# A change to a kernel

A Trainium2 kernel in raw Bass. Each change is traced through the code before it is run; then its result is given, and at the end why.

## The kernel

This version passes the check below. Parts that the changes do not touch are left out, as marked.

~~~python
from contextlib import ExitStack
import concourse.bass as bass
from concourse import mybir
F32 = mybir.dt.float32
F32R = mybir.dt.float32r
BF16 = mybir.dt.bfloat16
I8 = mybir.dt.int8
U8 = mybir.dt.uint8
I32 = mybir.dt.int32
ALU = mybir.AluOpType
ACT = mybir.ActivationFunctionType
AX = mybir.AxisListType
P = 128
# ... lines 14 to 17 left out
ROUND_MAGIC = 1.5 * 2.0 ** 23
RSQRT_MAGIC = float(0x5F3759DF)
NORM_OPS = 13
# ... lines 21 to 23 left out
def positive(value):
    return value > 0 if isinstance(value, int) else True
def build_program(nc, x, ctx_t, ctx_n, row_mask, wq, wk, wv, wo, bo, gate, ffn_up, ffn_b1, ffn_down, ffn_b2,
                  w_int8, w_scale, q_bias, out):
    S, B, D = x.shape
    KT = D // P
    C = ctx_n.shape[1]
    CP = C + C % 2
    JT = 3
    CJ = C // JT
# ... lines 34 to 38 left out
    HID = ffn_up.shape[3]
    MT = HID // P
# ... lines 41 to 43 left out
    GB = 4
    NG = B // GB
# ... lines 46 to 49 left out
    with ExitStack() as ctx:
        def sb(name, shape, dt=F32, stack=ctx):
            return stack.enter_context(nc.sbuf_tensor(name, shape, dt))
        def sem(name):
            return ctx.enter_context(nc.semaphore(name))
        bank = [ctx.enter_context(nc.psum_tensor(f"bank{i}", [P, 512], F32)) for i in range(8)]
        bank_b = bank[7][:, :].bitcast(BF16)
        heads_bank = [bank[6], bank[7]]
        x_all = sb("x_all", [S, B, D])
        ident = sb("ident", [P, P])
        ident_b = sb("ident_b", [P, P], BF16)
        bo_row = sb("bo_row", [S, D])
        xn_t = sb("xn_t", [P, KT, B, S])
        class Norm:
            def __init__(self, name, n):
                self.stats = sb(f"{name}_stats", [S, n, 6])
                self.moments = sb(f"{name}_moments", [S, n, 2])
# ... lines 67 to 71 left out
                self.step = sem(f"{name}_step")
        norm1, norm2, norm3, norm4 = Norm("norm1", B), Norm("norm2", 1), Norm("norm3", GB), Norm("norm4", B)
        b1_col = sb("b1_col", [P, 3, MT])
# ... lines 75 to 78 left out
        gate_rep = sb("gate_rep", [P, KT, P])
        mask_words = sb("mask_words", [S, B // 4], I32)
        mask_u8 = mask_words[:, :].bitcast(U8)
        mask_bias = sb("mask_bias", [S, B])
        neg_max = sb("neg_max", [S, 4])
        row_sum = sb("row_sum", [S, 4])
        row_rcp = sb("row_rcp", [S, 4])
        xn = [sb(f"xn{i}", [S, D]) for i in range(2)]
        wi_words = sb("wi_words", [P, KT, D // 4], I32)
        wi_raw = wi_words[:, :, :].rearrange("p k n -> p (k n)").bitcast(I8)
        ws_row = sb("ws_row", [S, 2, D])
        qb_row = sb("qb_row", [S, 2, D])
        stage = [sb(f"stage{i}", [P, 2048]) for i in range(2)]
        up_hi, up_lo, down_hi, down_lo = {}, {}, {}, {}
        def ffn_weights(e, stack):
            up_hi[e] = sb(f"up_hi{e}", [P, KT, HID], F32R, stack)
            up_lo[e] = sb(f"up_lo{e}", [P, KT, HID], F32R, stack)
            down_hi[e] = sb(f"down_hi{e}", [P, MT, D], F32R, stack)
            down_lo[e] = sb(f"down_lo{e}", [P, MT, D], F32R, stack)
        ffn_weights(SHARED, ctx)
        with ExitStack() as attn:
            wq_sb = sb("wq_sb", [P, KT, INNER], F32, attn)
            wo_sb = sb("wo_sb", [P, H // 2, D], F32, attn)
            wk_hi, wk_lo = (sb(f"wk_{n}", [P, KT, INNER], F32R, attn) for n in ("hi", "lo"))
            wv_hi, wv_lo = (sb(f"wv_{n}", [P, KT, INNER], F32R, attn) for n in ("hi", "lo"))
            ctx_raw = sb("ctx_raw", [P, KT, CP], F32, attn)
            ctx_hi, ctx_lo = (sb(f"ctx_{n}", [P, KT, CP], F32R, attn) for n in ("hi", "lo"))
            k_stack = [sb(f"k_stack{c}", [P, HH, CP], F32R, attn) for c in range(2)]
            q_parts = [sb(f"q_parts{c}", [P, 2, 2, PAIRS, S], F32R, attn) for c in range(2)]
            v_sb = [sb(f"v{c}", [CJ, JT, 512], F32, attn) for c in range(2)]
            probs = [sb(f"probs{i}", [S, C], F32, attn) for i in range(4)]
            probs_t = [sb(f"probs_t{i}", [CJ, JT, S], F32, attn) for i in range(2)]
            heads_t = sb("heads_t", [P, PAIRS, S], F32, attn)
        ring_more = [sb(f"ring_more{i}", [P, JT * D + KT * CP]) for i in range(2)]
        ring = [stage[0][:, :], stage[1][:, :], ring_more[0][:, :], ring_more[1][:, :]]
        ring_n = [r[0:CJ, 0:JT * D].rearrange("p (j d) -> p j d", j=JT) for r in ring]
        ring_t = [r[:, JT * D:JT * D + KT * CP].rearrange("p (k c) -> p k c", k=KT) for r in ring]
        with ExitStack() as ffn:
            ffn_weights(EXPERT0, ffn)
            ffn_weights(EXPERT1, ffn)
            xs_hi, xs_lo = ([sb(f"xs_{n}{e}", [P, KT, GT], F32R, ffn) for e in range(3)] for n in ("hi", "lo"))
            not_one = sb("not_one", [P, GT], F32, ffn)
            hid = [sb(f"hid{i}", [P, GT], F32, ffn) for i in range(2)]
            hid_hi, hid_lo = ([sb(f"hid_{n}{i}", [P, GT], F32R, ffn) for i in range(3)] for n in ("hi", "lo"))
            y_t = sb("y_t", [P, KT, GT], F32, ffn)
            xn += [sb(f"xn{i}", [S, D], F32, ffn) for i in range(2, GB)]
        work = sb("work", [P, 3 * 1024])
        xq_t = [work[:, i * 256:i * 256 + KT * S].rearrange("p (k s) -> p k s", k=KT) for i in range(2)]
        energy = [work[0:S, 512 + 384 * i:512 + 384 * i + C] for i in range(2)]
        attn_p = [work[0:S, 1280 + 384 * i:1280 + 384 * i + C] for i in range(2)]
        attn_t = [work[0:CJ, 2048 + 384 * i:2048 + 384 * i + JT * S].rearrange("p (j s) -> p j s", j=JT)
                  for i in range(2)]
        extreme = sb("extreme", [S, 2, B])
        abs_row = sb("abs_row", [S, 1])
        abs_all = sb("abs_all", [S, 1])
        x_scale_rcp = sb("x_scale_rcp", [S, 1])
        x_scale = sb("x_scale", [S, 1])
        wi = sb("wi", [P, KT, D], BF16)
        normal = [stage[b // 8][0:S, (b % 8) * D:(b % 8 + 1) * D] for b in range(B)]
        ratio = [work[0:S, GB * D * i:GB * D * (i + 1)] for i in range(2)]
        xi = work[0:S, 2 * GB * D:5 * GB * D // 2].bitcast(BF16).rearrange("s (g d) -> s g d", g=GB)
        xi_t = sb("xi_t", [P, 2 * GB, S], BF16)
        result = [r[0:S, 0:GB * D] for r in ring_more]
        x_loaded = [sem(f"x_loaded{i}") for i in range(2)]
        small_loaded = sem("small_loaded")
        wq_loaded = sem("wq_loaded")
        wo_loaded = sem("wo_loaded")
        stage_loaded = [sem(f"stage_loaded{i}") for i in range(2)]
# ... lines 147 to 155 left out
        xn_t_ready = [sem(f"xn_t_ready{i}") for i in range(3)]
# ... lines 157 to 174 left out
        not_one_ready = sem("not_one_ready")
# ... lines 176 to 185 left out
        ring_n_loaded = [sem(f"ring_n_loaded{i}") for i in range(4)]
        ring_t_loaded = [sem(f"ring_t_loaded{i}") for i in range(4)]
        energy_ready = sem("energy_ready")
        masked_ready = sem("masked_ready")
        neg_ready = sem("neg_ready")
        p2_ready = sem("p2_ready")
        p2_turned = sem("p2_turned")
        p2_t_ready = sem("p2_t_ready")
        rcp2_ready = sem("rcp2_ready")
        mix_ready = sem("mix_ready")
        x2_added = sem("x2_added")
# ... lines 197 to 199 left out
        extreme_step = sem("extreme_step")
        normal_ready = sem("normal_ready")
        mask_ready = sem("mask_ready")
# ... lines 203 to 205 left out
        query_ready = sem("query_ready")
# ... lines 207 to 211 left out
        bias_added = sem("bias_added")
        result_ready = sem("result_ready")
        out_stored = [sem(f"out_stored{i}") for i in range(2)]
        block = ctx.enter_context(nc.Block())
# ... lines 216 to 222 stand in the diff
            return 5 * f + k + 1
        def split_unit(first, project, u, c, s):
            if s == 0:
                return None if first and c == 0 else (u, HH - 1, c)
            return (u + 1, s - 1, 1 - c) if project else None
        def halves(b, last):
            return [(0, 2 * b, True, b), (1, 2 * b + 1, not last, b + 1)]
# ... lines 230 to 234 left out
        def _(eng):
            eng.dma_start(x_all[:, 0:GB, :], x[:, 0:GB, :]).then_inc(x_loaded[0], 16)
            def load_matrix(i):
                if i >= 2:
                    eng.wait_ge(weights_split, i - 1)
                eng.dma_start(stage[i % 2][:, :], MATRICES[i][0].rearrange("p a b -> p (a b)")) \
# ... lines 241 to 244 left out
            eng.dma_start(ctx_raw[:, :, 0:C], ctx_t[0]).then_inc(ctx_loaded, 16)
            load_matrix(1)
            eng.dma_start(x_all[:, GB:B, :], x[:, GB:B, :]).then_inc(x_loaded[1], 16)
            eng.dma_start(wo_sb[:, :, :], wo).then_inc(wo_loaded, 16)
            eng.wait_ge(ctx_split, 1)
            eng.dma_start(ctx_raw[:, :, 0:C], ctx_t[1]).then_inc(ctx_loaded, 16)
# ... lines 251 to 256 left out
            def batch(b):
# ... lines 258 to 260 left out
                eng.dma_start(ctx_raw[:, :, 0:C], ctx_t[b + 2]).then_inc(ctx_loaded, 16)
# ... lines 262 to 274 left out
            def load_ring_n(b, r):
                eng.dma_start(ring_n[r], ctx_n[b].rearrange("(j p) d -> p j d", j=JT)).then_inc(ring_n_loaded[r], 16)
            def load_ring_t(b, r):
                eng.dma_start(ring_t[r][:, :, 0:C], ctx_t[b]).then_inc(ring_t_loaded[r], 16)
# ... lines 279 to 282 left out
            with eng.Fori(1, B // 4) as q:
                for r in range(4):
                    eng.wait_ge(energy_ready, 4 * q + r - 3)
                    load_ring_t(4 * q + r, r)
                    eng.wait_ge(mix_ready, 4 * q + r - 3)
# ... lines 288 to 294 left out
            for i in range(2):
                eng.wait_ge(out_stored[i], 16 * NG)
        @block.gpsimd
        def _(eng):
            eng.memset(ctx_raw[:, :, C:CP], 0.0).then_inc(consts, 1)
            eng.memset(ident[:, :], 0.0).then_inc(pool_step, 1)
# ... lines 301 to 306 left out
            def add_bo(b):
                eng.wait_ge(xn_ready[0], b + 1)
                eng.tensor_tensor(x_all[:, b, :], x_all[:, b, :], bo_row[:, :], ALU.add).then_inc(bo_added, 1)
            def batch(b, last=False):
                for c, u, project, _ in halves(b, last):
                    for s in range(HH):
# ... lines 313 to 316 left out
                        eng.tensor_tensor(probs[r][:, :], probs[r][:, :], row_rcp[:, r:r + 1].broadcast_to([S, C]),
                                          ALU.mult).then_inc(probs_ready, 1)
# ... lines 319 to 325 left out
            eng.partition_all_reduce(abs_all[:, :], abs_row[:, :], S, bass.bass_isa.ReduceOp.max).then_inc(all_max, 1)
            eng.wait_ge(normal_ready, B)
            for i in range(NG):
                for j in range(2):
                    xc = x_all[:, GB * i + 2 * j:GB * i + 2 * j + 2, :]
                    eng.tensor_tensor(xc, xc, qb_row[:, :, :], ALU.add).then_inc(bias_added, 1)
            for i in range(NG):
                for j in range(2):
# ... lines 334 to 336 left out
                    eng.tensor_tensor(half, half, x_all[:, GB * i + 2 * j:GB * i + 2 * j + 2, :]
                                      .rearrange("s a d -> s (a d)"), ALU.add).then_inc(result_ready, 1)
        @block.scalar
        def _(eng):
# ... lines 341 to 358 left out
            def tokens_out(which, b, psum):
                eng.wait_ge(xn_turned[which], b + 1)
                eng.activation(xn_t[:, :, b, :], psum[:, 0:KT * S].rearrange("p (k s) -> p k s", k=KT), ACT.Copy) \
                   .then_inc(xn_t_ready[which], 1)
# ... lines 363 to 384 left out
            def probs_out(g):
                eng.wait_ge(turned_ready, g + 1)
                eng.activation(probs_t[1][:, :, :], bank[5][0:CJ, 0:JT * S].rearrange("p (j s) -> p j s", j=JT),
                               ACT.Copy).then_inc(probs_t_ready[1], 1)
            def batch(b, first=False, last=False):
                for c, u, project, _ in halves(b, last):
                    for s in range(HH):
# ... lines 392 to 403 left out
                        eng.activation(probs[r][:, :], bank[2 + s % 2][0:S, 0:C], ACT.Exp,
                                       bias=neg_max[:, r:r + 1], accum_out=row_sum[:, r:r + 1]) \
# ... lines 406 to 409 left out
            tokens_out(0, 0, heads_bank[0])
# ... lines 411 to 415 left out
            with eng.Fori(1, B - 1) as b:
                batch(b)
            batch(B - 1, last=True)
            probs_out(B * H - 1)
            heads_out(2 * B - 1, 1)
            tokens_out(1, B - 1, heads_bank[0])
            def group_out(g):
                for i in range(2):
                    eng.wait_ge(xn_turned[2], 2 * g + i + 1)
                    for j in range(2):
                        o = eng.activation(xn_t[:, :, GB * g + 2 * i + j, :],
# ... lines 427 to 442 stand in the diff
                for k in range(KT):
# ... lines 444 to 488 stand in the diff
                               ACT.Copy).then_inc(xi_t_ready, 1)
            eng.wait_ge(scale_step, 4)
            eng.wait_ge(normal_ready, B)
            for i in range(NG):
                if i >= 2:
                    eng.wait_ge(clip_ready, i - 1)
                src = stage[i // 2][0:S, (i % 2) * GB * D:(i % 2 + 1) * GB * D]
                eng.activation(ratio[i % 2], src, ACT.Copy, scale=x_scale_rcp[:, 0:1]).then_inc(ratio_ready, 1)
                if i >= 1:
                    xi_out(i - 1)
            xi_out(NG - 1)
        @block.vector
        def _(eng):
            def split_matrix_lo(i):
                _, hi, lo = MATRICES[i]
                eng.wait_ge(weights_hi, i + 1)
                eng.tensor_tensor(lo[:, :, :].rearrange("p a b -> p (a b)"), stage[i % 2][:, :],
# ... lines 506 to 518 left out
            def norm_stats(norm, j, b):
                eng.bn_stats(norm.stats[:, j, :], x_all[:, b, :]).then_inc(norm.step, 1)
            def norm_moments(norm, j):
                eng.bn_aggr(norm.moments[:, j, :], norm.stats[:, j, :]).then_inc(norm.step, 1)
            def norm_op(norm, base, i, cols, scale=None):
                var, half, term, bits, rstd = (t[:, cols] for t in (norm.var, norm.half, norm.term, norm.bits,
                                                                    norm.rstd))
                if i != 1:
                    eng.wait_ge(norm.step, base + i)
# ... lines 528 to 533 left out
                elif i == 3:
                    o = eng.tensor_scalar(bits, bits, -1.0, RSQRT_MAGIC, ALU.mult, ALU.add)
                elif i == NORM_OPS:
                    o = eng.tensor_scalar(rstd, rstd, scale, None, ALU.mult)
                elif i % 3 == 1:
                    o = eng.tensor_tensor(term, rstd, rstd, ALU.mult)
                elif i % 3 == 2:
                    o = eng.tensor_tensor(term, term, half, ALU.mult)
                else:
                    o = eng.scalar_tensor_tensor(out=rstd, in0=term, scalar=1.5, in1=rstd, op0=ALU.add, op1=ALU.mult)
                o.then_inc(norm.step, 1)
            def norm_batches(norm, base, first, n, scale=None):
                for b in range(first, first + n):
                    norm_stats(norm, b, b)
                eng.wait_ge(norm.step, base + n)
                for b in range(first, first + n):
                    norm_moments(norm, b)
                for i in range(NORM_OPS):
                    norm_op(norm, base + 2 * n, i, slice(first, first + n))
                eng.wait_ge(norm.step, base + 2 * n + NORM_OPS)
            def normalise(which, norm, b, j, dest):
                return eng.tensor_scalar(dest[:, :], x_all[:, b, :], norm.moments[:, j, 0:1],
                                         norm.rstd[:, bass.ds(j, 1)], ALU.subtract, ALU.mult) \
                          .then_inc(xn_ready[which], 1)
            eng.wait_ge(x_loaded[0], 16)
            norm_batches(norm1, 0, 0, GB)
            normalise(0, norm1, 0, 0, xn[0])
            split_ctx(0)
            split_matrix_lo(0)
            def unit_lo(f, k, cf):
                eng.wait_ge(hi_ready, hi_count(f, k))
                if k == Q_UNIT:
                    ps = bank[0][:, 0:PAIRS * S].rearrange("p (a s) -> p a s", a=PAIRS)
                    for e in range(2):
                        rows = slice(DH * e, DH * e + DH)
                        q = eng.scalar_tensor_tensor(out=q_parts[cf][rows, e, 1], in0=ps[rows], scalar=SCALE,
                                                     in1=q_parts[cf][rows, e, 0].bitcast(F32),
                                                     op0=ALU.mult, op1=ALU.subtract)
# ... lines 572 to 579 left out
            def rcp(g, r):
                eng.wait_ge(exp_ready, g + 1)
                eng.reciprocal(row_rcp[:, r:r + 1], row_sum[:, r:r + 1]).then_inc(rcp_ready, 1)
# ... lines 583 to 590 left out
            def batch(b, first=False, last=False):
                for c, u, project, bf in halves(b, last):
                    for s in range(HH):
# ... lines 594 to 600 left out
                        eng.tensor_reduce(neg_max[:, n % 4:n % 4 + 1], bank[2 + s % 2][0:S, 0:C], AX.X, ALU.max,
                                          negate=True).then_inc(max_ready, 1)
# ... lines 603 to 619 left out
            def norm2_waits(b, c, s):
                if (c, s) == (0, WO_STEP + 2):
                    eng.wait_ge(x_added, 2 * b + 2)
                if (c, s) == (0, WO_STEP + 3):
                    eng.wait_ge(norm2.step, (2 + NORM_OPS) * b + 1)
            def norm2_steps(b, c, s):
# ... lines 626 to 633 left out
                if c == 1 and s == 5:
                    eng.wait_ge(norm2.step, base + 2 + NORM_OPS)
# ... lines 636 to 656 left out
            eng.tensor_tensor(b2_col[:, :], b2_part[:, 0, :], b2_part[:, 1, :], ALU.add).then_inc(gate_step, 1)
            eng.wait_ge(gate_step, 2)
            eng.tensor_tensor(b2_col[:, :], b2_col[:, :], b2_part[:, 2, :], ALU.add).then_inc(gate_step, 1)
            eng.tensor_copy(gate_rep[:, :, :], gate_diff[:, :].rearrange("p (k a) -> p k a", a=1)
                            .broadcast_to([P, KT, P])).then_inc(gate_step, 1)
            eng.tensor_scalar(mask_bias[:, :], mask_u8, 1.0, NEG_BIG, ALU.subtract, ALU.mult).then_inc(mask_ready, 1)
            def split_shared(g):
                src = xn_t[:, :, bass.ds(GB * g, GB), :].rearrange("p k b s -> p k (b s)")
                eng.tensor_copy(xs_hi[SHARED][:, :, :], src).then_inc(xs_step, 1)
# ... lines 666 to 674 stand in the diff
                    for k in range(KT):
                        o = eng.tensor_tensor(part[EXPERT0][:, k, :], part[SHARED][:, k, :].bitcast(F32),
                                              not_one[:, :], ALU.mult)
                    o.then_inc(xs_step if part is xs_hi else xs_ready, 1)
            def mask_expert1(g):
                eng.wait_ge(xs_ready, 3 * g + 2)
                for part in (xs_hi, xs_lo):
# ... lines 682 to 691 stand in the diff
                    eng.tensor_tensor(hid_lo[n % 3][:, :], hid[n % 2][:, :], hid_hi[n % 3][:, :].bitcast(F32),
                                      ALU.subtract).then_inc(hid_ready, 1)
# ... lines 694 to 725 stand in the diff
            def y_update(g):
                for i in range(2):
                    eng.wait_ge(y_turned, 2 * g + i + 1)
                    xg = x_all[:, bass.ds(GB * g + 2 * i, 2), :]
                    eng.tensor_tensor(xg, xg, bank[6 + i][0:S, :].rearrange("s (b d) -> s b d", b=2), ALU.add) \
# ... lines 731 to 736 stand in the diff
            with eng.Fori(1, NG - 1) as g:
# ... lines 738 to 791 stand in the diff
            eng.wait_ge(norm4.step, 2 * B)
            eng.wait_ge(extreme_step, 2 * B)
            for e in range(2):
                eng.tensor_tensor(extreme[:, e, :], extreme[:, e, :], norm4.moments[:, :, 0], ALU.subtract) \
                   .then_inc(extreme_step, 1)
            for i in range(NORM_OPS):
                norm_op(norm4, 2 * B, i, slice(0, B))
            eng.wait_ge(norm4.step, 2 * B + NORM_OPS)
            eng.wait_ge(extreme_step, 2 * B + 2)
            for e in range(2):
                eng.tensor_tensor(extreme[:, e, :], extreme[:, e, :], norm4.rstd[:, :], ALU.mult) \
                   .then_inc(extreme_step, 1)
            eng.wait_ge(extreme_step, 2 * B + 4)
            eng.tensor_reduce(abs_row[:, :], extreme[:, :, :], AX.XY, ALU.max, apply_absolute_value=True) \
               .then_inc(scale_step, 1)
            eng.tensor_copy(wi[:, :, :].rearrange("p k n -> p (k n)"), wi_raw).then_inc(scale_step, 1)
            for b in range(B):
                eng.tensor_scalar(normal[b], x_all[:, b, :], norm4.moments[:, b, 0:1], norm4.rstd[:, b:b + 1],
                                  ALU.subtract, ALU.mult).then_inc(normal_ready, 1)
            eng.wait_ge(all_max, 1)
            eng.tensor_scalar(x_scale[:, :], abs_all[:, :], 1.0 / QMAX, QUANT_EPS, ALU.mult, ALU.max) \
               .then_inc(scale_step, 1)
            eng.wait_ge(scale_step, 3)
            eng.reciprocal(x_scale_rcp[:, :], x_scale[:, :]).then_inc(scale_step, 1)
            def rescale(i):
                if i >= 2:
                    eng.wait_ge(out_stored[i % 2], 32 * (i // 2))
                for j in range(2):
                    eng.wait_ge(acc_ready, 2 * i + j + 1)
                    eng.scalar_tensor_tensor(out=result[i % 2][:, 2 * D * j:2 * D * j + 2 * D],
                                             in0=bank[2 * (i % 2) + j][0:S, :], scalar=x_scale[:, 0:1],
                                             in1=ws_row[:, :, :].rearrange("s a d -> s (a d)"),
                                             op0=ALU.mult, op1=ALU.mult).then_inc(scaled_ready, 1)
            for i in range(NG):
                eng.wait_ge(ratio_ready, i + 1)
                eng.tensor_scalar(ratio[i % 2], ratio[i % 2], QMAX, -QMAX - 1.0, ALU.min, ALU.max) \
                   .then_inc(clipped, 1)
                eng.wait_ge(clipped, i + 1)
                if i >= 1:
                    eng.wait_ge(xi_turned, i)
                eng.tensor_scalar(xi.rearrange("s g d -> s (g d)"), ratio[i % 2], ROUND_MAGIC, ROUND_MAGIC,
                                  ALU.add, ALU.subtract).then_inc(clip_ready, 1)
                if i >= 1:
                    rescale(i - 1)
            rescale(NG - 1)
        @block.tensor
        def _(eng):
            def turn_tokens(which, b, psum):
                eng.wait_ge(xn_ready[which], b + 1)
                for k in range(KT):
                    t = eng.transpose(psum[:, k * S:(k + 1) * S], xn[which][:, k * P:(k + 1) * P], ident[0:S, 0:S])
                t.then_inc(xn_turned[which], 1)
            def unit(f, k, cf, bf):
                if positive(unit_count(f, k) - 1):
                    eng.wait_ge(proj_used[k % 2], unit_count(f, k) - 1)
                if k == Q_UNIT:
                    if cf == 0:
                        eng.wait_ge(xn_t_ready[0], bf + 1)
# ... lines 850 to 854 left out
                else:
# ... lines 856 to 858 left out
                    for kt in range(KT):
                        if k < V_UNIT:
# ... lines 861 to 863 left out
                            dest = bank[k % 2][:, 0:CP]
                        else:
# ... lines 866 to 868 left out
                            dest = bank[k % 2][0:CJ, :]
# ... lines 870 to 890 left out
            def mix_values(g, u, c, s, tokens_turned=None):
                if s == 0:
# ... lines 893 to 896 left out
                    if c == 0 and positive(u - 2):
                        eng.wait_ge(xn_t_ready[1], tokens_turned)
                    if c == 1:
                        eng.wait_ge(xn_t_ready[0], tokens_turned)
# ... lines 901 to 946 left out
            with eng.Fori(1, B - 1) as b:
                batch(b)
            batch(B - 1, last=True)
# ... lines 950 to 956 left out
            turn_tokens(1, B - 1, heads_bank[0])
            def gate_difference(g):
                for k in range(KT):
                    m = eng.matmul(bank[5][:, 0:GT], gate_rep[:, k, :],
                                   xn_t[:, k, bass.ds(GB * g, GB), :].rearrange("p b s -> p (b s)"),
# ... lines 962 to 967 stand in the diff
                        for k in range(KT):
                            t = eng.transpose(bank[6 + i][0:S, j * D + k * P:j * D + (k + 1) * P],
                                              y_t[:, k, (2 * i + j) * S:(2 * i + j + 1) * S], ident[:, :])
                    t.then_inc(y_turned, 1)
            def down(g, n):
                e, m = divmod(n, MT)
                eng.wait_ge(hid_ready, STAGES * g + n + 1)
                if n == 0 and positive(g):
# ... lines 976 to 978 left out
                for k in range(KT):
                    w = [t[e][:, m, k * P:(k + 1) * P] for t in (down_hi, down_lo)]
                    for i, (wp, ap) in enumerate(split_products((w, (hid_hi[n % 3][:, :], hid_lo[n % 3][:, :])))):
                        mm = eng.matmul(bank[3 + k][:, 0:GT], wp, ap, start=(n == 0 and i == 0),
# ... lines 983 to 985 left out
            def turn_group(g):
                eng.wait_ge(y_added, 2 * g + 2)
                for i in range(2):
                    eng.wait_ge(xn_ready[2], GB * g + 2 * i + 2)
                    for j in range(2):
                        for k in range(KT):
                            a = KT * j + k
# ... lines 993 to 998 stand in the diff
                    if m == 0:
                        eng.wait_ge(xs_ready, 3 * g + e + 1)
                        if isinstance(g, int) and g == 0:
                            eng.wait_ge(weights_split, 3 + 2 * e)
                    if positive(STAGES * g + n - 2):
                        eng.wait_ge(relu_ready, STAGES * g + n - 2)
                    i = 0
                    for k in range(KT):
                        w = [t[e][:, k, m * P:(m + 1) * P] for t in (up_hi, up_lo)]
                        for wp, ap in split_products((w, (xs_hi[e][:, k, :], xs_lo[e][:, k, :]))):
# ... lines 1009 to 1020 stand in the diff
                down(g, STAGES - 1)
            eng.wait_ge(xn_t_ready[1], B)
            eng.wait_ge(gate_step, 4)
            gate_difference(0)
            feed_forward(0, first=True)
            with eng.Fori(1, NG - 1) as g:
                feed_forward(g)
# ... lines 1028 to 1074 stand in the diff
                    eng.wait_ge(xi_t_ready, i)
                for a in range(KT * GB):
                    j, k = divmod(a, KT)
                    m = eng.transpose(bank_b[:, a * S:(a + 1) * S], xi[:, j, k * P:(k + 1) * P], ident_b[0:S, 0:S])
# ... lines 1079 to 1081 left out
                for h in range(2):
                    if i >= 2:
                        eng.wait_ge(scaled_ready, 2 * (i - 2) + h + 1)
                    for j in range(2):
                        for k in range(KT):
                            m = eng.matmul(bank[2 * (i % 2) + h][0:S, j * D:(j + 1) * D],
# ... lines 1088 to 1134 left out
~~~

## The check

Each version is built for the chip and then run in the instruction-level simulator with its race detector on. The run must end, and the outputs must be finite and agree with the reference within bounds. A version can fail by a data race, a semaphore race, a deadlock, NaN or inf, wrong values, a read of memory that it has not written, or a refusal by the build. The simulator fills memory that was never written with NaN and refuses most reads of bytes that still belong to an earlier tile.

## Change 1, to the kernel above

~~~diff
--- before.py
+++ after.py
@@ -216,7 +216,13 @@
         Q_UNIT, K_UNIT, V_UNIT = 0, 1, 5
         WO_STEP = 4
         NORM_STEP = 6
-        GATE_STAGE, TURN_GROUP_STAGE = 12, 14
+        TURN_Y_STAGE, UPDATE_STAGE, STATS_STAGE, MOMENTS_STAGE, RSTD_STAGE, NORMAL_STAGE = 1, 2, 3, 4, 5, 8
+        GATE_STAGE, TURN_GROUP_STAGE = 7, 9
+        ATTEND_STAGES = (11, 14, 17, 19)
+        def attending(n, step):
+            return [j for j, start in enumerate(ATTEND_STAGES) if start + step == n]
+        def attention_banks(j, tail):
+            return (bank[2 + j % 2], bank[4 + j % 2], bank[6 + j % 2]) if tail else (bank[5], bank[6], bank[7])
         def unit_count(f, k):
             return 4 * f + k // 2 + 1
         def hi_count(f, k):
@@ -427,16 +433,46 @@
                                            bank[6 + i][:, j * KT * S:(j + 1) * KT * S]
                                            .rearrange("p (k s) -> p k s", k=KT), ACT.Copy)
                     o.then_inc(xn_t_ready[2], 1)
+            def query(t, j):
+                eng.activation(xq_t[j % 2], xn_t[:, :, t, :], ACT.Copy).then_inc(query_ready, 1)
+            def masked(t, j, tail=False):
+                eng.wait_ge(energy_ready, t + 1)
+                before = t - 1 if tail else t
+                if positive(before):
+                    eng.wait_ge(p2_ready, before)
+                eng.activation(energy[j % 2], attention_banks(j, tail)[0][0:S, 0:C], ACT.Identity,
+                               bias=mask_bias[:, bass.ds(t, 1)]).then_inc(masked_ready, 1)
+            def soft(t, j):
+                eng.wait_ge(neg_ready, t + 1)
+                eng.activation(attn_p[j % 2], energy[j % 2], ACT.Exp, bias=neg_max[:, j:j + 1],
+                               accum_out=row_sum[:, j:j + 1]).then_inc(p2_ready, 1)
+            def attn_out(t, j, tail=False):
+                eng.wait_ge(p2_turned, t + 1)
+                eng.activation(attn_t[j % 2], attention_banks(j, tail)[1][0:CJ, 0:JT * S]
+                               .rearrange("p (j s) -> p j s", j=JT), ACT.Copy).then_inc(p2_t_ready, 1)
             def relus(g, first=False):
+                t0 = GB * (g - 1)
                 for n in range(STAGES):
                     e, m = divmod(n, MT)
+                    if not first:
+                        if n == TURN_GROUP_STAGE + 1:
+                            group_out(g - 1)
+                        for j in attending(n, 1):
+                            masked(t0 + j, j)
+                        for j in attending(n, 3):
+                            attn_out(t0 + j, j)
+                        if n == ATTEND_STAGES[0] - 1:
+                            eng.wait_ge(xn_t_ready[2], 2 * g)
                     eng.wait_ge(up_ready, STAGES * g + n + 1)
                     if positive(STAGES * g + n - 1):
                         eng.wait_ge(hid_ready, STAGES * g + n - 1)
                     eng.activation(hid[n % 2][:, :], bank[n % 3][:, 0:GT], ACT.Relu, bias=b1_col[:, e, m:m + 1]) \
                        .then_inc(relu_ready, 1)
-                    if n == TURN_GROUP_STAGE and not first:
-                        group_out(g - 1)
+                    if not first:
+                        for j in attending(n, 1):
+                            soft(t0 + j, j)
+                        for j in attending(n, -1):
+                            query(t0 + j, j)
                 eng.wait_ge(down_ready, g + 1)
                 if not first:
                     eng.wait_ge(y_turned, 2 * g)
@@ -444,45 +480,23 @@
                     eng.activation(y_t[:, k, :], bank[3 + k][:, 0:GT], ACT.Identity, bias=b2_col[:, k:k + 1]) \
                        .then_inc(y_ready, 1)
             eng.wait_ge(gate_step, 4)
+            eng.wait_ge(mask_ready, 1)
             relus(0, first=True)
             with eng.Fori(1, NG) as g:
                 relus(g)
             group_out(NG - 1)
-            eng.wait_ge(mask_ready, 1)
-            def query(t, r):
-                eng.activation(xq_t[r % 2], xn_t[:, :, t, :], ACT.Copy).then_inc(query_ready, 1)
-            def masked(t, r):
-                eng.wait_ge(energy_ready, t + 1)
-                if positive(t - 1):
-                    eng.wait_ge(p2_ready, t - 1)
-                eng.activation(energy[r % 2], bank[2 + r % 2][0:S, 0:C], ACT.Identity,
-                               bias=mask_bias[:, bass.ds(t, 1)]).then_inc(masked_ready, 1)
-            def soft(t, r):
-                eng.wait_ge(neg_ready, t + 1)
-                eng.activation(attn_p[r % 2], energy[r % 2], ACT.Exp, bias=neg_max[:, r:r + 1],
-                               accum_out=row_sum[:, r:r + 1]).then_inc(p2_ready, 1)
-            def attn_out(t, r):
-                eng.wait_ge(p2_turned, t + 1)
-                eng.activation(attn_t[r % 2], bank[4 + r % 2][0:CJ, 0:JT * S].rearrange("p (j s) -> p j s", j=JT),
-                               ACT.Copy).then_inc(p2_t_ready, 1)
-            def attend(q, first=False, last=False):
-                for r in range(4):
-                    t = 4 * q + r
-                    masked(t, r)
-                    if not (last and r >= 3):
-                        query(t + 1, r + 1)
-                    if not (first and r < 1):
-                        soft(t - 1, (r - 1) % 4)
-                    if not (first and r < 2):
-                        attn_out(t - 2, (r - 2) % 4)
-            query(0, 0)
-            attend(0, first=True)
-            with eng.Fori(1, B // 4 - 1) as q:
-                attend(q)
-            attend(B // 4 - 1, last=True)
-            soft(B - 1, 3)
-            attn_out(B - 2, 2)
-            attn_out(B - 1, 3)
+            t0 = B - GB
+            eng.wait_ge(xn_t_ready[2], 2 * NG)
+            query(t0, 0)
+            query(t0 + 1, 1)
+            for j in range(GB):
+                masked(t0 + j, j, tail=True)
+                if 1 <= j < GB - 1:
+                    query(t0 + j + 1, j + 1)
+                if j >= 1:
+                    attn_out(t0 + j - 1, j - 1, tail=True)
+                soft(t0 + j, j)
+            attn_out(t0 + 3, 3, tail=True)
             def xi_out(i):
                 eng.wait_ge(xi_turned, i + 1)
                 eng.activation(xi_t[:, :, :], bank_b[:, 0:2 * GB * S].rearrange("p (a s) -> p a s", a=2 * GB),
@@ -666,9 +680,10 @@
                 eng.wait_ge(xs_step, 3 * g + 1)
                 eng.tensor_tensor(xs_lo[SHARED][:, :, :], src, xs_hi[SHARED][:, :, :].bitcast(F32), ALU.subtract) \
                    .then_inc(xs_ready, 1)
-            def mask_expert0(g):
+            def choose_experts(g):
                 eng.wait_ge(gate_ready, g + 1)
                 eng.tensor_scalar(not_one[:, :], bank[5][:, 0:GT], 0.0, None, ALU.is_le).then_inc(not_one_ready, 1)
+            def mask_expert0(g):
                 eng.wait_ge(not_one_ready, g + 1)
                 eng.wait_ge(xs_ready, 3 * g + 1)
                 for part in (xs_hi, xs_lo):
@@ -682,10 +697,34 @@
                     o = eng.tensor_tensor(part[EXPERT1][:, :, :], part[SHARED][:, :, :].bitcast(F32),
                                           part[EXPERT0][:, :, :].bitcast(F32), ALU.subtract)
                     o.then_inc(xs_step if part is xs_hi else xs_ready, 1)
+            def largest(t, j):
+                eng.wait_ge(masked_ready, t + 1)
+                eng.tensor_reduce(neg_max[:, j:j + 1], energy[j % 2], AX.X, ALU.max, negate=True) \
+                   .then_inc(neg_ready, 1)
+            def rcp2(t, j):
+                eng.wait_ge(p2_ready, t + 1)
+                eng.reciprocal(row_rcp[:, j:j + 1], row_sum[:, j:j + 1]).then_inc(rcp2_ready, 1)
+            def update(t, j, tail=False):
+                eng.wait_ge(mix_ready, t + 1)
+                eng.wait_ge(rcp2_ready, t + 1)
+                eng.scalar_tensor_tensor(out=x_all[:, t, :], in0=attention_banks(j, tail)[2][0:S, 0:D],
+                                         scalar=row_rcp[:, j:j + 1], in1=x_all[:, t, :],
+                                         op0=ALU.mult, op1=ALU.add).then_inc(x2_added, 1)
+            def last_stats(t):
+                norm_stats(norm4, t, t)
+                for e, op in enumerate((ALU.max, ALU.min)):
+                    eng.tensor_reduce(extreme[:, e, bass.ds(t, 1)], x_all[:, t, :], AX.X, op).then_inc(extreme_step, 1)
             def hidden(g, first=False, last=False):
+                t0 = GB * (g - 1)
                 for n in range(STAGES):
                     if not first:
                         norm3_waits(g - 1, n)
+                        for j in attending(n, 1):
+                            largest(t0 + j, j)
+                        for j in attending(n, 2):
+                            rcp2(t0 + j, j)
+                        for j in attending(n, 4):
+                            update(t0 + j, j)
                     eng.wait_ge(relu_ready, STAGES * g + n + 1)
                     eng.tensor_copy(hid_hi[n % 3][:, :], hid[n % 2][:, :]).then_inc(hid_rounded, 1)
                     eng.wait_ge(hid_rounded, STAGES * g + n + 1)
@@ -694,32 +733,37 @@
                     if first and n in (1, 5, 9, 13):
                         split_matrix(EARLY + (n - 1) // 4)
                     if not first:
-                        if n == 4:
+                        if n == UPDATE_STAGE:
                             y_update(g - 1)
                         norm3_steps(g - 1, n)
-                    if n == GATE_STAGE - 2 and not last:
+                        for j in attending(n, 4):
+                            eng.wait_ge(x2_added, t0 + j + 1)
+                            last_stats(t0 + j)
+                    if n == GATE_STAGE + 1 and not last:
+                        choose_experts(g + 1)
+                    if n == MT + 2 and not last:
                         split_shared(g + 1)
-                    if n == 2 * MT + 3 and not last:
+                    if n == 2 * MT + 2 and not last:
                         mask_expert0(g + 1)
                 if not last:
                     mask_expert1(g + 1)
             def norm3_waits(g, n):
-                if n == 5:
+                if n == STATS_STAGE:
                     eng.wait_ge(y_added, 2 * g + 2)
-                if n == 6:
+                if n == MOMENTS_STAGE:
                     eng.wait_ge(norm3.step, (2 * GB + NORM_OPS + 1) * g + GB)
             def norm3_steps(g, n):
                 base = (2 * GB + NORM_OPS + 1) * g
-                if n == 5:
+                if n == STATS_STAGE:
                     for j in range(GB):
                         norm_stats(norm3, j, GB * g + j)
-                if n == 6:
+                if n == MOMENTS_STAGE:
                     for j in range(GB):
                         norm_moments(norm3, j)
-                if 7 <= n < 12:
-                    for i in range(3 * (n - 7), min(3 * (n - 7) + 3, NORM_OPS + 1)):
+                if RSTD_STAGE <= n < NORMAL_STAGE:
+                    for i in range(5 * (n - RSTD_STAGE), min(5 * (n - RSTD_STAGE) + 5, NORM_OPS + 1)):
                         norm_op(norm3, base + 2 * GB, i, slice(0, GB), XSCALE)
-                if n == 12:
+                if n == NORMAL_STAGE:
                     eng.wait_ge(norm3.step, base + 2 * GB + NORM_OPS + 1)
                     for j in range(GB):
                         normalise(2, norm3, GB * g + j, j, xn[j])
@@ -731,6 +775,7 @@
                        .then_inc(y_added, 1)
             eng.wait_ge(xn_t_ready[1], B)
             split_shared(0)
+            choose_experts(0)
             mask_expert0(0)
             mask_expert1(0)
             hidden(0, first=True)
@@ -738,54 +783,20 @@
                 hidden(g)
             hidden(NG - 1, last=True)
             y_update(NG - 1)
-            for n in range(5, 13):
+            for n in range(STATS_STAGE, NORMAL_STAGE + 1):
                 norm3_waits(NG - 1, n)
                 norm3_steps(NG - 1, n)
-            def largest(t, r):
-                eng.wait_ge(masked_ready, t + 1)
-                eng.tensor_reduce(neg_max[:, r:r + 1], energy[r % 2], AX.X, ALU.max, negate=True) \
-                   .then_inc(neg_ready, 1)
-            def rcp2(t, r):
-                eng.wait_ge(p2_ready, t + 1)
-                eng.reciprocal(row_rcp[:, r:r + 1], row_sum[:, r:r + 1]).then_inc(rcp2_ready, 1)
-            def update(t, r):
-                eng.wait_ge(mix_ready, t + 1)
-                eng.wait_ge(rcp2_ready, t + 1)
-                eng.scalar_tensor_tensor(out=x_all[:, t, :], in0=heads_bank[r % 2][0:S, 0:D],
-                                         scalar=row_rcp[:, r:r + 1], in1=x_all[:, t, :],
-                                         op0=ALU.mult, op1=ALU.add).then_inc(x2_added, 1)
-            def last_stats(t):
-                norm_stats(norm4, t, t)
-                for e, op in enumerate((ALU.max, ALU.min)):
-                    eng.tensor_reduce(extreme[:, e, bass.ds(t, 1)], x_all[:, t, :], AX.X, op).then_inc(extreme_step, 1)
-            def attend(q, first=False):
-                for r in range(4):
-                    t = 4 * q + r
-                    if not first:
-                        eng.wait_ge(x2_added, t - 3)
-                    largest(t, r)
-                    if not (first and r < 2):
-                        rcp2(t - 2, (r - 2) % 4)
-                    if not (first and r < 3):
-                        update(t - 3, (r - 3) % 4)
-                    if not first:
-                        last_stats(t - 4)
-            attend(0, first=True)
-            with eng.Fori(1, B // 4) as q:
-                attend(q)
-            rcp2(B - 2, 2)
-            update(B - 3, 1)
-            eng.wait_ge(x2_added, B - 3)
-            last_stats(B - 4)
-            rcp2(B - 1, 3)
-            update(B - 2, 2)
-            eng.wait_ge(x2_added, B - 2)
-            last_stats(B - 3)
-            update(B - 1, 3)
-            eng.wait_ge(x2_added, B - 1)
-            last_stats(B - 2)
-            eng.wait_ge(x2_added, B)
-            last_stats(B - 1)
+            t0 = B - GB
+            for j in range(GB + 3):
+                if j < GB:
+                    largest(t0 + j, j)
+                if 2 <= j < GB + 2:
+                    update(t0 + j - 2, j - 2, tail=True)
+                if 1 <= j < GB + 1:
+                    rcp2(t0 + j - 1, j - 1)
+                if j >= 3:
+                    eng.wait_ge(x2_added, t0 + j - 2)
+                    last_stats(t0 + j - 3)
             eng.wait_ge(norm4.step, B)
             for b in range(B):
                 norm_moments(norm4, b)
@@ -962,6 +973,8 @@
                                    start=(k == 0), stop=(k == KT - 1))
                 m.then_inc(gate_ready, 1)
             def turn_y(g):
+                if positive(g):
+                    eng.wait_ge(x2_added, GB * g)
                 for i in range(2):
                     eng.wait_ge(y_ready, KT * g + KT)
                     for j in range(2):
@@ -993,6 +1006,35 @@
                             t = eng.transpose(bank[6 + i][:, a * S:(a + 1) * S],
                                               xn[2 * i + j][:, k * P:(k + 1) * P], ident[0:S, 0:S])
                     t.then_inc(xn_turned[2], 1)
+            def energies(g, j, tail=False):
+                t = GB * g + j
+                eng.wait_ge(query_ready, t + 1)
+                eng.wait_ge(ring_t_loaded[j], 16 * (g + 1))
+                before = t - 1 if tail else t
+                if positive(before):
+                    eng.wait_ge(masked_ready, before)
+                for k in range(KT):
+                    m = eng.matmul(attention_banks(j, tail)[0][0:S, 0:C], xq_t[j % 2][:, k, :],
+                                   ring_t[j][:, k, 0:C], start=(k == 0), stop=(k == KT - 1))
+                m.then_inc(energy_ready, 1)
+            def turn_attn(g, j, tail=False):
+                t = GB * g + j
+                eng.wait_ge(p2_ready, t + 1)
+                for i in range(JT):
+                    m = eng.transpose(attention_banks(j, tail)[1][0:CJ, i * S:(i + 1) * S],
+                                      attn_p[j % 2][:, i * CJ:(i + 1) * CJ], ident[0:S, 0:S])
+                m.then_inc(p2_turned, 1)
+            def mix_context(g, j, tail=False):
+                t = GB * g + j
+                eng.wait_ge(p2_t_ready, t + 1)
+                eng.wait_ge(ring_n_loaded[j], 16 * (g + 1))
+                before = t - 1 if tail else t
+                if positive(before):
+                    eng.wait_ge(x2_added, before)
+                for i in range(JT):
+                    m = eng.matmul(attention_banks(j, tail)[2][0:S, 0:D], attn_t[j % 2][:, i, :],
+                                   ring_n[j][:, i, :], start=(i == 0), stop=(i == JT - 1))
+                m.then_inc(mix_ready, 1)
             def feed_forward(g, first=False, last=False):
                 for n in range(STAGES):
                     e, m = divmod(n, MT)
@@ -1009,12 +1051,21 @@
                             mm = eng.matmul(bank[n % 3][:, 0:GT], wp, ap, start=(i == 0), stop=(i == 3 * KT - 1))
                             i += 1
                     mm.then_inc(up_ready, 1)
-                    if n == 2 and not first:
+                    if n == TURN_Y_STAGE and not first:
                         turn_y(g - 1)
                     if n == GATE_STAGE and not last:
                         gate_difference(g + 1)
                     if n == TURN_GROUP_STAGE and not first:
                         turn_group(g - 1)
+                    if not first:
+                        for j in attending(n, 0):
+                            if j == 0 and not last:
+                                eng.wait_ge(not_one_ready, g + 2)
+                            energies(g - 1, j)
+                        for j in attending(n, 2):
+                            turn_attn(g - 1, j)
+                        for j in attending(n, 3):
+                            mix_context(g - 1, j)
                     if n >= 2:
                         down(g, n - 2)
                 down(g, STAGES - 2)
@@ -1028,47 +1079,13 @@
             feed_forward(NG - 1, last=True)
             turn_y(NG - 1)
             turn_group(NG - 1)
-            def energies(q, r):
-                t = 4 * q + r
-                eng.wait_ge(query_ready, t + 1)
-                eng.wait_ge(ring_t_loaded[r], 16 * (q + 1))
-                if positive(t - 1):
-                    eng.wait_ge(masked_ready, t - 1)
-                for k in range(KT):
-                    m = eng.matmul(bank[2 + r % 2][0:S, 0:C], xq_t[r % 2][:, k, :], ring_t[r][:, k, 0:C],
-                                   start=(k == 0), stop=(k == KT - 1))
-                m.then_inc(energy_ready, 1)
-            def turn_attn(t, r):
-                eng.wait_ge(p2_ready, t + 1)
-                for j in range(JT):
-                    m = eng.transpose(bank[4 + r % 2][0:CJ, j * S:(j + 1) * S],
-                                      attn_p[r % 2][:, j * CJ:(j + 1) * CJ], ident[0:S, 0:S])
-                m.then_inc(p2_turned, 1)
-            def mix_context(t, q, r):
-                eng.wait_ge(p2_t_ready, t + 1)
-                eng.wait_ge(ring_n_loaded[r], 16 * (q + 1))
-                if positive(t - 1):
-                    eng.wait_ge(x2_added, t - 1)
-                for j in range(JT):
-                    m = eng.matmul(heads_bank[r % 2][0:S, 0:D], attn_t[r % 2][:, j, :], ring_n[r][:, j, :],
-                                   start=(j == 0), stop=(j == JT - 1))
-                m.then_inc(mix_ready, 1)
-            def attend(q, first=False):
-                for r in range(4):
-                    t = 4 * q + r
-                    energies(q, r)
-                    if not (first and r < 2):
-                        turn_attn(t - 2, (r - 2) % 4)
-                    if not (first and r < 3):
-                        mix_context(t - 3, q if r == 3 else q - 1, (r - 3) % 4)
-            attend(0, first=True)
-            with eng.Fori(1, B // 4) as q:
-                attend(q)
-            turn_attn(B - 2, 2)
-            mix_context(B - 3, B // 4 - 1, 1)
-            turn_attn(B - 1, 3)
-            mix_context(B - 2, B // 4 - 1, 2)
-            mix_context(B - 1, B // 4 - 1, 3)
+            for j in range(GB + 2):
+                if j < GB:
+                    energies(NG - 1, j, tail=True)
+                if 2 <= j:
+                    mix_context(NG - 1, j - 2, tail=True)
+                if 1 <= j < GB + 1:
+                    turn_attn(NG - 1, j - 1, tail=True)
             for i in range(NG):
                 eng.wait_ge(clip_ready, i + 1)
                 if i >= 1:
~~~

### Trace

1. Hunks in order.
- H1: new stage constants; GATE_STAGE 12→7, TURN_GROUP_STAGE 14→9; ATTEND_STAGES (11, 14, 17, 19); non-tail attention uses bank[5], bank[6], bank[7].
- H2 (scalar): query, masked, soft, attn_out move into relus; group_out moves to the top of n=10; new wait on xn_t_ready[2].
- H3 (scalar): mask_ready wait hoisted; tail for the last group only.
- H4 (vector): choose_experts is split from mask_expert0.
- H5/H6 (vector): largest, rcp2, update, last_stats go into hidden; norm3 at stages 3 to 8; split_shared at MT+2; mask_expert0 at 2*MT+2.
- H7/H8 (vector): choose_experts(0); new tail.
- H9 (tensor): turn_y waits x2_added.
- H10 to H12 (tensor): energies, turn_attn, mix_context go into feed_forward; new tail.

2. Sizes. `normal` indexes 8 blocks of D in 2048 columns, so D=256, KT=2, B=16, NG=4. GT=GB*S must fit a bank; `bank[6+i][:, a*S]` with a up to 3 allows S≤128, GT≤512. `stage` holds 2048 = KT*HID, so HID=1024 and MT=8; STAGES follows as 3*8=24 from divmod over three experts. The last attention step is 19+4=23, inside the range. bank[3+k] is banks 3 and 4; up uses banks 0 to 2; banks 5 to 7 are the shared ones.

3. bank[5]. gate_difference(g+1) writes at n=7. Was the earlier reader done? masked(t0+3) of trip g-1 read it at n=20; PE waited p2_ready for that token at n=21, and soft depends on neg_ready, which depends on masked_ready. Closed. choose_experts reads at vector n=8; energies j=0 waits `not_one_ready, g + 2`: counts are choose(0)=1, choose(g+1)=g+2. Correct. Later energies wait `masked_ready, t`. In the last trip no gate runs, and `before = t` covers t0-1.

4. not_one. choose_experts(g+1) at n=8 overwrites what mask_expert0(g) read at n=18 of the trip before; mask_expert1 waits `xs_ready, 3*g+2` on the same engine in between. Closed.

5. bank[6] and bank[7]. turn_y(g-1) at n=1 waits x2_added ≥ 4(g-1): at loop g=2 this is 4, the updates of tokens 0 to 3 made in trip 1, so bank[7] is free. bank[6]: attn_out precedes p2_t_ready, mix, update. turn_group at n=9 waits y_added. turn_attn j=0 at n=13 waits p2_ready, which comes from soft at scalar n=12, issued after the scalar wait `xn_t_ready[2], 2 * g` at n=10; group_out(g-1) brings it to 2g. Both banks are thus read out. turn_attn j follows mix j-1? j=0 mix at 14, j=1 turn at 16; j=1 mix 17, j=2 turn 19; j=2 mix 20, j=3 turn 21. Each mix waited p2_t_ready, so the bank[6] read had completed. mix waits `x2_added, t` for bank[7]. In tail turn_y(NG-1) waits 12. These hold.

6. xn_t, writer and readers. group_out(g-1) overwrites group g-1 only; gate and split_shared read group g+1, still the norm2 tokens. split_shared(g+1) at n=10 overwrites xs[SHARED]; the order `split_shared` before experts and `3 + 2*e` weights suggests SHARED is e=0, read by up matmuls n=0 to 7. Vector at n=10 waited relu_ready for n=10, so up n≤10 completed. mask_expert0 at n=18: expert e=1 read at n 8 to 15, done. Closed on that reading.

7. Small buffers. xq_t[j%2]: query j=2 at scalar n=16; energies j=0 completed, since masked(0) waited. query(3) at 18 against energies(1) at 14, masked at 15. Fine. attn_p[0] for j=2 at n=18: attn_out(0) waited p2_turned at 14. attn_p[1] for j=3 at 20: attn_out(1) at 17. attn_t[0] j=2 at n=20: p2_turned(2) is issued after mix(0); matmuls complete in program order per the Trainium skill, "TensorE: Matmul & The Clock Gate". energy: masked waits p2_ready t. row_sum[j] of the next trip: update waited rcp2_ready, then x2_added, turn_y, chain to soft. `work` and neg_max are allocated outside the ffn stack.

8. Deadlock within a trip. PE n=1 turn_y needs y_ready from the scalar end of trip g-1: available. Vector y_update at n=2 needs y_turned. PE n=9 turn_group needs xn_ready[2] from vector n=8, which needs relu 8, up 8, and gate_ready from n=7: issued earlier. Scalar n=10 group_out needs xn_turned: PE n=9. PE n=11 needs query from scalar after relu 10. Scalar n=12: masked, relu 12 (needs hid_ready ≥ 11, vector n=10), soft needs largest at the top of vector n=12, after vector n=11. PE n=13 turn_attn needs soft: fine. PE n=14: energies(1), mix(0) needs attn_out at the top of scalar 14. Vector top of 15 update. Scalar n=20: masked(3) waits p2_ready t=t0+3, soft(2) was at 18; attn_out(2) needs PE n=19. Vector n=19: rcp2(2); n=21 rcp2(3), update(2); n=23 update(3) needs mix at PE 22. No cycle among these three.

9. The ring. ring[0], ring[1] are stage[0], stage[1]. Ring loads now have to arrive by n=11 of trip 1. The waits ahead of the first ring loads are in left-out lines 279 to 282 and 262 to 274, which the diff does not alter. stage is used by split_matrix at n = 1, 5, 9, 13 of hidden(0), so the sync loads end in trip 0. The load loop waits `energy_ready, 4q+r-3` then `mix_ready`: q=1, r=0 needs 1, satisfied in trip 1; r=3 needs 4, n=22; energies of trip 2 come at n=11. No cycle. If the unseen wait were on a late FFN count it would hang, but ring_more is allocated before the ffn stack, so it does not alias FFN buffers, and the printed lines show no such dependence.

10. Tail. Tensor banks 2,3 for energy, 4,5 turned, 6,7 mix. energies(12) waits query_ready 13; query follows group_out and all y_t reads on scalar; `xn_t_ready[2], 2*NG` completes after them in the FIFO. energies(13) writes bank[3] after query 14. masked_ready before: 12 for t=13. t=14 waits 13, masked(12) on bank 2. Good. Scalar order: masked0, soft0, masked1, query2, attn_out0, soft1. query2 overwrites xq_t[0]; masked0 waited energy_ready 13. masked1 waits energy 14; PE order E0, E1, T0, E2, M0, T1. query3 follows masked2. attn_out0 needs T0, needs soft0. E2 needs query2, issued before attn_out0. T2 writes bank4 after M0, which waited p2_t_ready. attn_p[0] soft2 follows attn_out1, attn_out0. attn_t[0] attn_out2 waits T2, after M0. Vector: L0, L1, R0, L2, U0, R1. L2 needs masked2, needs E2 and p2_ready 13. M2 waits x2_added 13, U0. U1 needs M1, follows L3. No cycle. energy[0] by masked2: largest0 preceded soft0.

11. norm4. last_stats waits `x2_added, t+1`; totals B, 2B unchanged. update reads x_all after y_update and normalise, ordered through xn_turned. Operands keep their earlier engines; one PSUM input each. Loop-register indexing `x_all[:, t, :]` and `positive(before)` on registers are the same forms, with t0 = 4(g-1) ≥ 0; wait of value 0 at g=1 for t=0 in register loops is trivially met. Vector's rstd ops: 15 slots cover 14 ops.

12. Weighing. No printed line gives a race or cycle. The riskiest new access is energies writing bank[5] after the gate read, closed by `eng.wait_ge(not_one_ready, g + 2)`. Residual risk lies in the unseen waits before the first ring loads and in register use in larger loop bodies. The forecast is a pass.

Verdict before the run: it passes the check (chance of passing: 62 in 100).

### Result

The version read memory that it had not written, or went out of bounds.

~~~text
RuntimeError: Attempt to read data for sbuf tensor up_hi1 (id: 81) accessed memory that's potentially conflicting with
  - work (line 52, 
~~~

## Trying a fix

The message names a read of `up_hi1`, whose bytes may conflict with `work`; line 52 is the allocation helper, and the rest of the message is cut. `ffn_weights(EXPERT0, ffn)` is allocated in the `ffn` stack, and `work` only after that stack closes, so `work` reuses its first bytes. At 3*1024*4 = 12288 bytes it covers `up_hi1` (2*1024*4 = 8192) and half of the next 8192-byte weight. Trace step 7 noted `work` outside the stack but missed the reuse. Change 1 moved `query`, `masked`, `soft` and `attn_out` into `relus`, where they write `work` while later groups still read the weights. `last_stats` now writes `extreme` there too. All five need bytes disjoint from the live FFN tensors. Allocating them last in `ffn` leaves the other FFN addresses alone; `ratio` and `xi` run later and may keep `work`.

~~~diff
--- before.py
+++ after.py
@@ -123,11 +123,10 @@
             y_t = sb("y_t", [P, KT, GT], F32, ffn)
             xn += [sb(f"xn{i}", [S, D], F32, ffn) for i in range(2, GB)]
+            xq_t = [sb(f"xq_t{i}", [P, KT, S], F32, ffn)[:, :, :] for i in range(2)]
+            energy = [sb(f"energy{i}", [S, C], F32, ffn)[:, :] for i in range(2)]
+            attn_p = [sb(f"attn_p{i}", [S, C], F32, ffn)[:, :] for i in range(2)]
+            attn_t = [sb(f"attn_t{i}", [CJ, JT, S], F32, ffn)[:, :, :] for i in range(2)]
+            extreme = sb("extreme", [S, 2, B], F32, ffn)
         work = sb("work", [P, 3 * 1024])
-        xq_t = [work[:, i * 256:i * 256 + KT * S].rearrange("p (k s) -> p k s", k=KT) for i in range(2)]
-        energy = [work[0:S, 512 + 384 * i:512 + 384 * i + C] for i in range(2)]
-        attn_p = [work[0:S, 1280 + 384 * i:1280 + 384 * i + C] for i in range(2)]
-        attn_t = [work[0:CJ, 2048 + 384 * i:2048 + 384 * i + JT * S].rearrange("p (j s) -> p j s", j=JT)
-                  for i in range(2)]
-        extreme = sb("extreme", [S, 2, B])
         abs_row = sb("abs_row", [S, 1])
         abs_all = sb("abs_all", [S, 1])
~~~

The attention buffers and `extreme` become disjoint from every expert weight and FFN buffer, so `up_hi1` keeps its bytes. `work` is now written only after the last group, and with the tensors behind it stays within the 64 KiB of dead weights. The peak grows by 40*S + 16*C + 128 bytes per partition, at most about 11 KiB. S and C are not printed, so fit is the main risk; a hidden wait before the ring loads is the second. Chance of passing: 70 in 100.

The patched version was refused by the build.

~~~text
AssertionError: ran out of SBUF while allocating tensor xq_t0 (dt.float32[128, 2, 112]); need 896B, have 128B (base=229216, top=229344)
  line 1148, in kernel: build_program(nc, *args)
  line 125, in build_program: xq_t = [sb(f"xq_t{i}", [P, KT, S], F32, ffn)[:, :, :] for i in range(2)]
  line 52, in sb: return stack.enter_context(nc.sbuf_tensor(name, shape, dt))
~~~

### A second try, on top of the first

The run does not test the overlap; the first patch fell short on space. After the FFN tensors 229344 - 229216 = 128 bytes remain, and `xq_t0` needs 2*112*4 = 896. Hence S is 112, and only `extreme` (2*16*4 = 128) fits, exactly. The attention buffers must borrow bytes idle from scalar n=10 until the last mix. `y_t` is idle from `turn_y` until `down_ready`, and holds both `attn_t` (336 of 448 columns each). `xn[2]` and `xn[3]` are idle from `xn_turned[2]` until the next `normalise`, after `update` waited `mix_ready`; on P rows they hold `xq_t` (224 of 256). With C at most 384, each stage keeps 512 columns beyond its ring slot. One such tail serves both `energy` and `attn_p`: `soft` waits `neg_ready`, and each parity's next `masked` follows `attn_out`, which waited `p2_turned`.

~~~diff
--- before.py
+++ after.py
@@ -122,9 +122,10 @@
             hid_hi, hid_lo = ([sb(f"hid_{n}{i}", [P, GT], F32R, ffn) for i in range(3)] for n in ("hi", "lo"))
             y_t = sb("y_t", [P, KT, GT], F32, ffn)
-            xn += [sb(f"xn{i}", [S, D], F32, ffn) for i in range(2, GB)]
-            xq_t = [sb(f"xq_t{i}", [P, KT, S], F32, ffn)[:, :, :] for i in range(2)]
-            energy = [sb(f"energy{i}", [S, C], F32, ffn)[:, :] for i in range(2)]
-            attn_p = [sb(f"attn_p{i}", [S, C], F32, ffn)[:, :] for i in range(2)]
-            attn_t = [sb(f"attn_t{i}", [CJ, JT, S], F32, ffn)[:, :, :] for i in range(2)]
+            xn_wide = [sb(f"xn{i}", [P, D], F32, ffn) for i in range(2, GB)]
+            xn += [t[0:S, :] for t in xn_wide]
+            xq_t = [t[:, 0:KT * S].rearrange("p (k s) -> p k s", k=KT) for t in xn_wide]
+            energy = [t[0:S, 2048 - C:2048] for t in stage]
+            attn_p = energy
+            attn_t = [y_t[0:CJ, i, 0:JT * S].rearrange("p (j s) -> p j s", j=JT) for i in range(2)]
             extreme = sb("extreme", [S, 2, B], F32, ffn)
         work = sb("work", [P, 3 * 1024])
~~~

Only `extreme` adds bytes, and its 128 match the 128 that are left. No attention write now lands on expert weights, and each borrowed buffer is handed over and back through waits already in the code. New risks are the exact fit, the in-place exponential, the stage tails if C exceeds 384, and left-out code that touches a borrowed buffer. The first ring loads also rest on left-out waits. Chance of passing: 71 in 100.

The patched version passed the check.

The pass confirms that the borrowed buffers clear the fault, that `extreme` fits in the last 128 bytes, and that the in-place exponential holds; it was not run on a chip. The patch cures the fault and gives up no overlap: the attention steps stay in the loop. The risk that C exceeds 384 was not real: `CJ = C // JT` is the partition count of `ring_n`, at most 128, and three such parts make up C. The order of the first ring loads still rests on left-out waits; the pass is evidence for it here. `energy`, `xq_t` and `attn_t` were tested only together, so none is proven alone.

## Why change 1 failed

The rule comes from the code and the message: a tensor allocated after a `with ExitStack()` block has closed may take that block's bytes, so its first write must follow the last read or write of the block's tensors on those bytes, unless the bytes are handed over and back through waits and the block's tensors are written again before they are read.

In the passing kernel the first write to `work`, `query(0, 0)`, came after `group_out(NG - 1)`, when every up matmul was over. That order alone protected the shared bytes.

A chip would multiply by overwritten weights and give wrong values (not run).

The trace in hindsight. Step 7 went wrong: "`work` and neg_max are allocated outside the ffn stack." The words are true, but the step treated outside as disjoint without checking the order of allocation. `neg_max` is allocated before the stacks open and is safe; `work` is allocated after `ffn` closes.

Step 9 applied the right test to another buffer, "ring_more is allocated before the ffn stack", but not to `work`. The printed indentation, together with the first write to `xq_t` moving to n=10 of trip 1, showed the conflict before the run.

Step 11 counted the semaphores of `last_stats` but not the placement of `extreme`, which is also allocated after `ffn` and is written inside `hidden` by the change. The patched version moves it into the stack.

Step 10 speaks of "all y_t reads on scalar". Scalar writes `y_t` and reads `bank[3 + k]`. The ordering of bank[3] still holds.

Step 12 repeated the error of step 7: "No printed line gives a race or cycle." The printed place of `work` gives the conflict, so the risk did not lie only in unseen waits and register use.

To carry over. When a change moves a later phase into an earlier loop, list every SBUF tensor that the moved code writes and check whether it was allocated after a scoped stack closed. If it was, it may share bytes with that stack's tensors, and where it does, its first write must follow their last read or write, unless the bytes are handed over and back through waits and those tensors are written again before they are read.
